# A change to a kernel

A Trainium2 kernel in raw Bass. Each change is traced through the code before it is run; then its result is given, and at the end why.

## The inputs

From the reference program:

~~~python
kernel_name = 'mk_early_fusion_d1_tok_img4096_r4_e81023'
~~~

The reference program's inputs, by name, type and shape:

~~~text
x: float32 [16, 128, 64, 2]
txt: float32 [16, 32, 1024]
L0_tok_log_dt: float32 [128]
L0_tok_B: float32 [128, 64, 2]
L0_tok_inv_A_real: float32 [128, 64]
L0_tok_A_imag: float32 [128, 64]
L0_attn_Wq: float32 [1024, 1024]
L0_attn_Wk: float32 [1024, 256]
L0_attn_Wv: float32 [1024, 256]
L0_attn_Wo: float32 [1024, 1024]
L0_ffn_weight: float32 [1024, 1024]
L0_ffn_bias: float32 [1024]
L0_ffn_gate_w: float32 [8, 1024]
L0_ffn_in_channel_scale: float32 [8, 1024]
L0_ffn_out_channel_scale: float32 [8, 1024]
~~~

## The kernel

This version passes the check below. Parts that the changes do not touch are left out, as marked.

~~~python
import concourse.bass as bass
from concourse import mybir
from contextlib import ExitStack
import numpy as np
F32 = mybir.dt.float32
F16 = mybir.dt.float16
BF16 = mybir.dt.bfloat16
I32 = mybir.dt.int32
ALU = mybir.AluOpType
ACT = mybir.ActivationFunctionType
AX = mybir.AxisListType
P = 128
# ... lines 13 to 20 left out
HC = 8
def s4d_block(nc, par_d, xr_d, xi_d, digit_d, phase_d, h_d):
    with ExitStack() as ctx:
        def sb(name, shape, dt=F32):
            return ctx.enter_context(nc.sbuf_tensor(name, shape, dt))
        def sem(name):
            return ctx.enter_context(nc.semaphore(name))
# ... lines 28 to 51 left out
        ps = [[ctx.enter_context(nc.psum_tensor(f"s4_ps{s}{b}", [P, 4, P], F32)) for b in range(2)] for s in range(2)]
        loaded, loaded_x = sem("s4_loaded"), sem("s4_loaded_x")
        chain = sem("s4_chain")
        expo_in, expo_out = sem("s4_expo_in"), sem("s4_expo_out")
        low_amp = sem("s4_low_amp")
        trig_in, trig_out = sem("s4_trig_in"), sem("s4_trig_out")
        y_ready, low_product = sem("s4_y_ready"), sem("s4_low_product")
        whole_ready, ang_rounded, ang_in, ang_out = sem("s4_whole_ready"), sem("s4_ang_rounded"), sem("s4_ang_in"), sem("s4_ang_out")
        gr_ready, gi_ready, g_ready, low_ready = sem("s4_gr_ready"), sem("s4_gi_ready"), sem("s4_g_ready"), sem("s4_low_ready")
        multiplied, copied = sem("s4_multiplied"), sem("s4_copied")
        stored = sem("s4_stored")
# ... lines 63 to 80 left out
        def _(dve):
# ... lines 82 to 161 left out
            v.tensor_scalar(y1[MODES:P, :, :], a[MODES:P], -1.0, None, ALU.mult).then_inc(y_ready, 1)
            dve.wait_ge(y_ready, 1)
            dve.wait_ge(loaded_x, 32)
            def angle(q, s):
                dve.wait_ge(whole_ready, q + 1)
                dve.wait_ge(low_ready, q + 1)
                v.tensor_scalar(ang[:, s], whole[:, :, :], phase[:, 0:1], ROUND, ALU.add, ALU.add).then_inc(ang_rounded, 1)
                dve.wait_ge(ang_rounded, q + 1)
                v.scalar_tensor_tensor(ang[:, s], ang[:, s], ROUND, whole[:, :, :], ALU.subtract, ALU.subtract).then_inc(ang_in, 1)
            def operands(q, s):
# ... lines 172 to 177 left out
                v.tensor_tensor(g1[:, s], g1[:, s], g2[:, s], ALU.add).then_inc(g_ready, 1)
# ... lines 179 to 189 left out
        def _(pool):
# ... lines 191 to 196 left out
            pool.wait_ge(y_ready, 1)
# ... lines 198 to 209 left out
        def _(act):
# ... lines 211 to 231 left out
            def copy_out(q, s):
                act.wait_ge(multiplied, q + 1 + FREE)
                for b in range(2):
                    last = s_.copy(hall[:, :, bass.ds(q * HC + 4 * b, 4)], ps[s][b][:, :, :].rearrange("p h c -> p c h"))
                last.then_inc(copied, 1)
            sines(0, 0)
            with act.Fori(0, NCHUNK // 2 - 1) as it:
# ... lines 239 to 245 left out
        def _(pe):
            with pe.Fori(0, NCHUNK // 2) as it:
                for s in range(2):
# ... lines 249 to 251 left out
                    for k in range(HC):
                        last = nc.tensor.matmul(ps[s][k // 4][:, k % 4, :], lowp[:, s, k, :],
                                                g1[:, s, k].rearrange("p i c -> p (i c)"), start=True, stop=True)
                    last.then_inc(multiplied, 1)
DIM, T, NPAIR, KB = 1024, 320, 8, 8
NQ, NKV, HD = 32, 8, 32
EXPERTS = 8
EPS = 1e-5
XS = 32.0
SHIFT = 4096.0
# ... lines 262 to 271 stand in the diff
class Step:
    def __init__(self, p, back=True, front=True):
        self.p, self.q, self.back, self.front = p, p + 1, back, front
    def use(self, name):
        at = USES.index(name)
        b = at % BANKS
        here = [n for k, n in enumerate(USES) if k < at and k % BANKS == b]
        front_uses = sum(USES.index(n) % BANKS == b for n in FRONT)
# ... lines 280 to 284 left out
def rest(nc, D, h_d, out_d):
    with ExitStack() as ctx:
        def sb(name, shape, dt=F32):
            return ctx.enter_context(nc.sbuf_tensor(name, shape, dt))
        def sem(name):
            return ctx.enter_context(nc.semaphore(name))
        wqk = sb("wqk", [P, 2, KB, QKB * 256], F16)
# ... lines 292 to 300 left out
        ident = sb("ident", [P, P])
# ... lines 302 to 310 left out
def weights_block(nc, D, W):
    with ExitStack() as ctx:
        def sb(name, shape, dt=F32):
            return ctx.enter_context(nc.sbuf_tensor(name, shape, dt))
        def sem(name):
            return ctx.enter_context(nc.semaphore(name))
# ... lines 317 to 329 left out
        ld_c, ld_kv, ld_o, ld_f, ld_e = (sem(f"wl_{name}") for name in ("const", "wkv", "wo", "wf", "experts"))
        ld_q = [sem("wl_wq0"), sem("wl_wq1")]
        mxq = sb("wl_largest_q", [P, 2])
        chain, mx_ready, all_ready = sem("wl_chain"), sem("wl_mx"), sem("wl_all")
        sc_ready, hi_ready, lo_ready, sign_ready = sem("wl_scale"), sem("wl_hi"), sem("wl_lo"), sem("wl_sign")
# ... lines 335 to 358 left out
        def _(act):
            def hi(dst, src, k):
                nc.scalar.activation(dst, src, ACT.Copy, scale=scale[:, k:k + 1]).then_inc(hi_ready, 1)
# ... lines 362 to 375 left out
        def _(dve):
# ... lines 377 to 384 left out
            def scales(cols):
                link(v.tensor_scalar(mxa[:, cols], mxa[:, cols], 1e-30, 1e30, ALU.max, ALU.min))
                link(v.tensor_scalar(inv[:, cols].bitcast(I32), mxa[:, cols].bitcast(I32), 0x7F800000, None, ALU.bitwise_and))
                v.tensor_scalar(scale[:, cols].bitcast(I32), inv[:, cols].bitcast(I32), -1.0, float(254 << 23), ALU.mult, ALU.add).then_inc(sc_ready, 1)
# ... lines 389 to 405 left out
            largest(6, rawe[:, 1], slice(0, 32)).then_inc(mx_ready, 1)
            dve.wait_ge(ld_c, 64)
            v.tensor_copy(W["ident"][:, :], emask[:, 0:P])
# ... lines 409 to 445 left out
def pairs_block(nc, D, h_d, out_d, W):
    with ExitStack() as ctx:
        def sb(name, shape, dt=F32):
            return ctx.enter_context(nc.sbuf_tensor(name, shape, dt))
        def sem(name):
            return ctx.enter_context(nc.semaphore(name))
        wqk, wv, wo, wf, wg, experts, fac, bias = (W[n] for n in ("wqk", "wv", "wo", "wf", "wg", "experts", "fac", "bias"))
        cosT, sinT, ident, ident16, identb, maskA, maskB, maskK, avg, consts = (
            W[n] for n in ("cosT", "sinT", "ident", "ident16", "identb", "maskA", "maskB", "maskK", "avg", "consts"))
        xc = sb("xc", [P, KB, T])
        x1 = sb("x1", [P, 2, KB, T], F16)
        x2 = sb("x2", [P, 2, KB, T], F16)
        x1sq = x1[:, :, :, :].rearrange("p a k t -> p (a k t)").bitcast(F32).rearrange("p (k t) -> p k t", k=KB)
# ... lines 459 to 462 left out
        rt = sb("rt", [P, 2, 2, 2, T], F16)
        pf = sb("pf", [P, 3, 512])
        ph = sb("ph", [P, 2, 3, 512], F16)
        prod = pf[:, :, :].rearrange("p a c -> p (a c)")[:, 0:4 * T].rearrange("p (a t) -> p a t", a=4)
        rot = ph[:, :, :, :].rearrange("p a b c -> p (a b c)").bitcast(F32)[:, 0:4 * T].rearrange("p (s a t) -> p s a t", s=2, a=2)
        vv = sb("vv", [P, 2, 3, NKV, HD + 1], F16)
        att = sb("att", [P, 10, NKV, HD])
# ... lines 470 to 473 left out
        mt = rt[0:NQ, :, :, :, :].rearrange("p a b c t -> p (a b c t)")[:, 0:1024].rearrange("p (a c) -> p a c", a=2)
        sums = sb("sums", [P, T])
# ... lines 476 to 484 left out
        h_loaded, res_loaded, stored = sem("h_loaded"), sem("res_loaded"), sem("stored")
        stacked = [sem(f"stacked{j}") for j in range(QKB)]
        rows_loaded = sem("rows_loaded")
        pj_full = [sem(f"pj_full{b}") for b in range(BANKS)]
        pj_free = [sem(f"pj_free{b}") for b in range(BANKS)]
        sa_full = [sem(f"sa_full{b}") for b in range(3)]
        sa_free = [sem(f"sa_free{b}") for b in range(3)]
        dchain, achain = {"front": sem("dchain_front"), "back": sem("dchain_back")}, {i: sem(f"achain{i}") for i in (1, 2)}
        init = sem("init")
        sum_ready, squared, rough, norm_ready, hi_made, x_ready = (
            {i: sem(f"{name}{i}") for i in (1, 2)} for name in ("sum_ready", "squared", "rough", "norm_ready", "hi_made", "x_ready"))
        rot_ready, rot_hi, rope_ready = sem("rot_ready"), sem("rot_hi"), sem("rope_ready")
        v_hi, qb_ready = sem("v_hi"), sem("qb_ready")
# ... lines 498 to 503 stand in the diff
        block = ctx.enter_context(nc.Block())
        def full(eng, name, s):
            b, n = s.use(name)
            eng.wait_ge(pj_full[b], n + 1)
            return pj[b]
        def read(eng, name, s):
            b, n = s.use(name)
            eng.wait_ge(pj_free[b], n + 1 + CREDIT)
        def free(name):
            return pj_free[USES.index(name) % BANKS]
        def steps(eng, program):
            program(Step(-1, back=False))
            with eng.Fori(0, NPAIR - 1) as p:
                program(Step(p))
            program(Step(NPAIR - 1, front=False))
        BB = [slice(256, 288), slice(288, 320)]
        AB = [A0, A1]
        @block.sync
        def _(sp):
            def step(s):
                p, q = s.p, s.q
                if s.front and s.back:
                    sp.wait_ge(y_ready, KB * p + CREDIT)
                if s.front:
                    sp.dma_start(xc[:, :, 0:256], h_d[q, :, :, :, :].rearrange("j i b h -> j i (b h)")).then_inc(h_loaded, 16)
                    sp.dma_start(xc[:, :, 256:320], D["txt"][q, :, :, :]).then_inc(h_loaded, 16)
                if s.back:
                    sp.wait_ge(stored, 16 * p + CREDIT)
                    sp.dma_start(h2[:, :, 0:256], h_d[p, :, :, :, :].rearrange("j i b h -> j i (b h)")).then_inc(res_loaded, 16)
                    sp.dma_start(h2[:, :, 256:320], D["txt"][p, :, :, :]).then_inc(res_loaded, 16)
                if s.front:
                    for n, j in enumerate((4, 0, 1, 2, 3)):
                        sp.wait_ge(rope_ready, QKB * q + n + 1)
                        parts = (0, 1, 0) if j == 4 else (0, 0, 1)
                        for g, hl in enumerate(parts):
                            for ab in range(2):
                                r = 32 * g + 16 * ab
                                dst = ks[r:r + 16, :, :] if j == 4 else qs[r:r + 16, 8 * j:8 * j + 8, :]
                                sp.dma_start(dst, rt[:, n % 2, ab, hl, :]).then_inc(stacked[n], 16)
                    read(sp, "maxT", s)
                    for hl in range(2):
                        sp.dma_start(qs[96 + hl:97 + hl, :, 0:256], mt[:, hl, 0:256]).then_inc(rows_loaded, 16)
                        for b in range(2):
                            sp.dma_start(qs[96 + hl:97 + hl, :, BB[b]].rearrange("p (k h) q -> p k h q", h=4),
                                         mt[0:NKV, hl, 256 + 128 * b:384 + 128 * b].rearrange("p (h q) -> p h q", h=4)).then_inc(rows_loaded, 16)
                if s.back:
                    sp.wait_ge(f_done, KB * (p + 1))
                    sp.dma_start(out_d[p, :, :, :], h2[:, :, :]).then_inc(stored, 16)
            steps(sp, step)
            sp.wait_ge(stored, 16 * NPAIR + CREDIT)
        @block.tensor
        def _(pe):
            mm = nc.tensor.matmul
            def bank(name, s):
                b, n = s.use(name)
                pe.wait_ge(pj_free[b], n + CREDIT)
                return pj[b], pj_full[b]
            def split_product(out, w_hi, w_lo, x, cols=slice(0, T)):
                for k in range(KB):
                    mm(out, w_hi(k), x[:, 0, k, cols], start=(k == 0), stop=False)
                    mm(out, w_hi(k), x[:, 1, k, cols], start=False, stop=False)
                    last = mm(out, w_lo(k), x[:, 0, k, cols], start=False, stop=(k == KB - 1))
                return last
            def average(name, s, i, n):
                ps, f = bank(name, s)
                pe.wait_ge(sum_ready[i], 2 * (s.q if i == 1 else s.p) + n)
                mm(ps[:, 0:T], avg[:, :], sums[:, :], start=True, stop=True).then_inc(f, 1)
# ... lines 571 to 576 stand in the diff
                        s_ = sa[b][:, :].rearrange("p (h q) -> p h q", h=4)
                        mm(s_, identb[:, :], maskK[:, 0:P].unsqueeze(1).broadcast_to([P, 4, P]), start=True, stop=False, skip_group_check=True)
                        mm(s_, ks[0:98, kv, AB[b]], qs[0:98, 4 * kv:4 * kv + 4, AB[b]],
                           start=False, stop=True, skip_group_check=True).then_inc(sa_full[b], 1)
                    pe.wait_ge(sa_free[2], 16 * p + 8 + kv + CREDIT)
                    for b in range(2):
# ... lines 583 to 589 left out
                def values(kv):
                    ps, f = bank(f"pv{kv}", s)
                    o = ps[:, 0:330].rearrange("p (n d) -> p n d", n=10)
                    def weighted(n, terms):
                        for i, (sl, c, t) in enumerate(terms):
                            c = slice(c, c + 128)
                            mm(o[:, n, :], ph[:, 0, sl, c], vv[:, 0, t, kv, :], start=(i == 0), stop=False)
                            mm(o[:, n, :], ph[:, 0, sl, c], vv[:, 1, t, kv, :], start=False, stop=False)
                            last = mm(o[:, n, :], ph[:, 1, sl, c], vv[:, 0, t, kv, :], start=False, stop=(i == len(terms) - 1))
                        return last
                    for b in range(2):
                        pe.wait_ge(split_ready[b], NKV * p + kv + 1)
                        for h in range(4):
                            last = weighted(4 * b + h, [(b, 128 * h, b)])
                        last.then_inc(split_used[b], 1)
                    pe.wait_ge(split_ready[2], NKV * p + kv + 1)
                    for b in range(2):
                        last = weighted(8 + b, [(2, 128 * b, b), (2, 256 + 128 * b, 2)])
                    last.then_inc(f, 1)
                def attention():
                    pe.wait_ge(rows_loaded, 96 * (p + 1))
                    scores(0)
                    for kv in range(NKV):
# ... lines 613 to 625 stand in the diff
                            last = nc.tensor.transpose(ps[:, 256 * kh + 128 * b:256 * kh + 128 * b + 128], att[:, 8 + b, 4 * kh:4 * kh + 4, :].rearrange("p k d -> p (k d)"), ident[:, :])
                    last.then_inc(f, 1)
                    read(pe, "atB", s)
                def o_product(m):
                    ps, f = bank(f"o{m}", s)
                    c = slice(128 * m, 128 * m + 128)
                    split_product(ps[:, 0:T], lambda k: wo[:, 0, k, c], lambda k: wo[:, 1, k, c], x2).then_inc(f, 1)
                def qk_product(j):
                    for a in range(2):
                        ps, f = bank(f"qk{j}{'ab'[a]}", s)
                        c = slice(256 * j + 128 * a, 256 * j + 128 * a + 128)
                        split_product(ps[:, 0:T], lambda k: wqk[:, 0, k, c], lambda k: wqk[:, 1, k, c], x1).then_inc(f, 1)
                def v_product(t):
                    if t != 1:
                        ps, f = bank("v01" if t < 2 else "v2", s)
                    else:
                        ps, f = pj[s.use("v01")[0]], pj_full[s.use("v01")[0]]
                    cols = (A0, A1, slice(192, 320))[t]
                    o = ps[:, 256 * (t % 2):256 * (t % 2) + 256]
                    for k in range(KB):
                        mm(o, x1[:, 0, k, cols], wv[:, 0, k, :], start=(k == 0), stop=False)
                        mm(o, x1[:, 0, k, cols], wv[:, 1, k, :], start=False, stop=False)
                        last = mm(o, x1[:, 1, k, cols], wv[:, 0, k, :], start=False, stop=(k == KB - 1))
                    if t >= 1:
                        last.then_inc(f, 1)
                def maxima_scores(kv):
                    if kv % 2 == 0:
                        pe.wait_ge(stacked[kv // 2 + 1], 96 * (q + 1) + CREDIT)
                        pe.wait_ge(qb_ready, 4 * q + kv // 2 + 1)
                    if kv == 0:
                        pe.wait_ge(stacked[0], 96 * (q + 1) + CREDIT)
                    for b in range(2):
                        pe.wait_ge(sa_free[b], 16 * q + kv + CREDIT)
                        s = sa[b][:, :].rearrange("p (h k) -> p h k", h=4)
                        mm(s, identb[:, :], maskA[:, :].unsqueeze(1).broadcast_to([P, 4, P]), start=True, stop=False, skip_group_check=True)
                        for h in range(4):
                            last = mm(s[:, h, :], qs[0:96, 4 * kv + h, AB[b]], ks[0:96, kv, AB[b]], start=False, stop=(h == 3), skip_group_check=True)
                        last.then_inc(sa_full[b], 1)
                    pe.wait_ge(sa_free[2], 16 * q + kv + CREDIT)
                    s = sa[2][:, 0:320].rearrange("p (b k) -> p b k", b=2)
                    mm(s[:, :, 128:160], identb[:, :], maskB[:, :].unsqueeze(1).broadcast_to([P, 2, 32]), start=True, stop=False, skip_group_check=True)
                    for b in range(2):
                        texts = qb[0:96, b, 4 * kv:4 * kv + 4, :].rearrange("p h q -> p (h q)")
                        mm(s[:, b, 0:128], texts, ks[0:96, kv, AB[b]], start=True, stop=False, skip_group_check=True)
                        last = mm(s[:, b, 128:160], texts, ks[0:96, kv, BB[b]], start=False, stop=(b == 1), skip_group_check=True)
                    last.then_inc(sa_full[2], 1)
                def maxima_by_head():
                    ps, f = bank("maxT", s)
                    for r in range(3):
                        pe.wait_ge(sa_free[r], 16 * q + NKV + CREDIT)
                    for b in range(2):
                        nc.tensor.transpose(ps[0:NQ, 128 * b:128 * b + 128], mxa[:, b].rearrange("p k h -> p (k h)"), ident[:, :])
                    for b in range(2):
                        last = nc.tensor.transpose(ps[0:NKV, 256 + 128 * b:384 + 128 * b], mxb[:, b, :], ident[:, :])
# ... lines 680 to 685 stand in the diff
                        o = ps[0:n, 8 * t:8 * t + 8]
                        for k in range(KB):
                            mm(o, x2[:, 0, k, cols], wg[:, 0, k, :], start=(k == 0), stop=False)
                            mm(o, x2[:, 0, k, cols], wg[:, 1, k, :], start=False, stop=False)
                            last = mm(o, x2[:, 1, k, cols], wg[:, 0, k, :], start=False, stop=(k == KB - 1))
                    last.then_inc(f, 1)
                def routing_by_expert():
                    ps, f = bank("routT", s)
                    pe.wait_ge(rout_ready, p + 1)
                    pt = ps[0:32, 0:160].bitcast(F16)
                    for t, cols in enumerate((A0, A1, BT)):
                        n = 64 if t == 2 else P
                        last = nc.tensor.transpose(pt[:, cols], rr[0:n, t, :, :].rearrange("p a e -> p (a e)"), ident16[0:n, 0:n])
                    last.then_inc(f, 1)
                    read(pe, "routT", s)
                def in_scale(m):
                    ps, f = bank(f"in{m}", s)
                    mm(ps[:, 0:T], experts[:, 0, 128 * m:128 * m + 128], rT[:, :], start=True, stop=True).then_inc(f, 1)
                def ffn_product(m):
                    c = slice(128 * m, 128 * m + 128)
                    ps, f = bank(f"os{m}", s)
                    mm(ps[:, 0:T], experts[:, 1, c], rT[:, :], start=True, stop=True).then_inc(f, 1)
                    ps, f = bank(f"f{m}", s)
                    if m == 0:
                        pe.wait_ge(y_ready, KB * (p + 1) + CREDIT)
                    for k in range(KB):
                        mm(ps[:, 0:T], wf[:, k, c], x2[:, 0, k, :], start=(k == 0), stop=False)
                        last = mm(ps[:, 0:T], wf[:, k, c], x2[:, 1, k, :], start=False, stop=(k == KB - 1))
# ... lines 714 to 722 stand in the diff
                        o_product(m)
                if s.front:
                    pe.wait_ge(x_ready[1], q + 1)
                    qk_product(4)
                if s.back:
                    average("mean2", s, 2, 1)
                if s.front:
                    qk_product(0)
                    qk_product(1)
                if s.back:
# ... lines 733 to 748 stand in the diff
                    for m in range(4, KB):
                        in_scale(m)
                if s.front:
# ... lines 752 to 760 stand in the diff
                    if s.back:
                        ffn_product(m)
            steps(pe, step)
        @block.scalar
        def _(act):
            A = nc.scalar.activation
            nc.scalar.preload_act_table_set("natural_log_exp_and_others")
            def step(s):
                p, q = s.p, s.q
                def squares(i, x, sq):
                    read(act, f"mean{i}", s)
# ... lines 772 to 777 left out
                def high(i, pair, x, dst):
                    act.wait_ge(norm_ready[i], pair + 1)
                    A(dst[:, 0], x, ACT.Copy).then_inc(hi_made[i], 1)
                def rope_hi(n):
                    act.wait_ge(rot_ready, QKB * q + n + 1)
                    if n >= 2:
                        act.wait_ge(stacked[n - 2], 96 * (q + 1) + CREDIT)
                    else:
                        act.wait_ge(stacked[4 - n], 96 * q + CREDIT)
                    A(rt[:, n % 2, :, 0, :], rot[:, n % 2], ACT.Copy).then_inc(rot_hi, 1)
# ... lines 788 to 791 left out
                def y_high(m):
                    read(act, f"in{m}", s)
                    A(x2[:, 0, m, :], xc[:, m, :], ACT.Copy).then_inc(y_hi, 1)
                def attention():
                    for kv in range(NKV):
                        for r in range(3):
                            act.wait_ge(sa_full[r], 16 * p + 8 + kv + 1)
                            if kv >= 1:
                                act.wait_ge(split_ready[r], NKV * p + kv)
                            A(pf[:, r, :], sa[r][:, :], ACT.Exp, scale=fac[:, 0:1]).then_inc(sa_free[r], 1)
# ... lines 802 to 804 left out
                        A(ph[:, 0, 2, :], pf[:, 2, :], ACT.Copy).then_inc(split_hi[2], 1)
                    for kh in range(2):
                        for b in range(2):
                            ps = full(act, f"atA{kh}{b}", s)
                            A(x2[:, 0, 4 * kh:4 * kh + 4, AB[b]], ps[:, :].rearrange("p (h q) -> p h q", h=4), ACT.Copy).then_inc(at_hi, 1)
                    ps = full(act, "atB", s)
                    for kh in range(2):
                        A(x2[:, 0, 4 * kh:4 * kh + 4, BT].rearrange("p h (b q) -> p b h q", b=2),
                          ps[:, 256 * kh:256 * kh + 256].rearrange("p (b h q) -> p b h q", b=2, h=4), ACT.Copy).then_inc(at_hi, 1)
                if s.back:
                    attention()
                if s.front:
                    squares(1, xc[:, :, :], x1sq)
                    rough_rstd(1, q)
                    high(1, q, xc[:, :, :], x1)
                    rope_hi(0)
                if s.back:
                    squares(2, xc[:, :, :], x2sq)
                if s.front:
                    rope_hi(1)
                    rope_hi(2)
                if s.back:
                    rough_rstd(2, p)
# ... lines 828 to 837 stand in the diff
                    v_high(0)
                    v_high(1)
                if s.back:
                    for m in range(4, KB):
                        y_high(m)
                if s.front:
# ... lines 844 to 850 left out
            steps(act, step)
        @block.gpsimd
        def _(pool):
            g = nc.gpsimd
            for s in (*pj_free, *sa_free, stored, y_ready, *stacked):
                pool.sem_inc(s, CREDIT)
            g.memset(ks[96:98, :, :], SHIFT).then_inc(init, 1)
# ... lines 858 to 871 stand in the diff
                n_own = {"front": 0, "back": 0}
                def own(part, ins):
                    n_own[part] += 1
                    ins.then_inc(dchain[part], 1)
                    dve.wait_ge(dchain[part], OWN[part] * (q if part == "front" else p) + n_own[part])
                def channel_sums(i, src):
                    v.tensor_reduce(sums[:, :], src.rearrange("p k t -> p t k"), AX.X, ALU.add).then_inc(sum_ready[i], 1)
                def centre(i, src, x):
                    ps = full(dve, f"mean{i}", s)
                    v.tensor_tensor(x, src, ps[:, 0:T].unsqueeze(1).broadcast_to([P, KB, T]), ALU.subtract).then_inc(free(f"mean{i}"), 1)
                def square_sums(i, pair, sq):
                    dve.wait_ge(squared[i], pair + 1)
                    channel_sums(i, sq)
                def normalise(i, pair, x):
# ... lines 886 to 888 left out
                    own(part, v.tensor_tensor(sums[:, :], rstd[:, :], rstd[:, :], ALU.mult))
                    v.scalar_tensor_tensor(nt[:, :], ps[:, 0:T], EPS, sums[:, :], ALU.add, ALU.mult).then_inc(free(f"var{i}"), 1)
                    read(dve, f"var{i}", s)
                    own(part, v.tensor_scalar(nt[:, :], nt[:, :], -0.5, 1.5, ALU.mult, ALU.add))
                    own(part, v.tensor_tensor(rstd[:, :], rstd[:, :], nt[:, :], ALU.mult))
                    v.scalar_tensor_tensor(x, x, XS, rstd[:, :].unsqueeze(1).broadcast_to([P, KB, T]),
# ... lines 895 to 908 stand in the diff
                    v.tensor_tensor(prod[:, 2], pa[:, 0:T], sinT[:, :], ALU.mult).then_inc(free(f"qk{j}a"), 1)
# ... lines 910 to 918 stand in the diff
                def v_low(t):
                    ps = full(dve, "v01" if t < 2 else "v2", s)
                    dve.wait_ge(v_hi, 3 * q + (2 if t < 2 else 3))
                    lo = v.scalar_tensor_tensor(vv[:, 1, t, :, 0:HD], ps[:, 256 * (t % 2):256 * (t % 2) + 256].rearrange("p (k d) -> p k d", k=NKV),
                                                1.0 / XS, vv[:, 0, t, :, 0:HD], ALU.mult, ALU.subtract)
                    if t >= 1:
                        lo.then_inc(free("v01" if t == 1 else "v2"), 1)
                def maxima(kv):
# ... lines 927 to 931 left out
                def maxima_split():
                    ps = full(dve, "maxT", s)
                    areas = ((NQ, slice(0, 256)), (NKV, slice(256, 512)))
                    for rows, cols in areas:
                        own("front", v.tensor_scalar(mt[0:rows, 0, cols], ps[0:rows, cols], -1.0 / SHIFT, None, ALU.mult))
                    for rows, cols in areas:
                        lo = v.scalar_tensor_tensor(mt[0:rows, 1, cols], ps[0:rows, cols], -1.0 / SHIFT, mt[0:rows, 0, cols], ALU.mult, ALU.subtract)
                    lo.then_inc(free("maxT"), 1)
                def attention_out(kv):
                    ps = full(dve, f"pv{kv}", s)
                    o = ps[:, 0:330].rearrange("p (n d) -> p n d", n=10)
                    own("back", v.reciprocal(rsum[:, :].unsqueeze(2), o[:, :, HD:HD + 1]))
                    v.tensor_tensor(att[:, :, kv, :], o[:, :, 0:HD], rsum[:, :].unsqueeze(2).broadcast_to([P, 10, HD]), ALU.mult).then_inc(free(f"pv{kv}"), 1)
                def attention():
                    for kv in range(NKV):
                        for r in range(2):
                            dve.wait_ge(sa_free[r], 16 * p + 8 + kv + 1 + CREDIT)
                            if kv >= 1:
                                dve.wait_ge(split_used[r], NKV * p + kv)
                            v.tensor_copy(ph[:, 0, r, :], pf[:, r, :]).then_inc(split_hi[r], 1)
                            dve.wait_ge(split_hi[r], NKV * p + kv + 1)
# ... lines 953 to 960 stand in the diff
                                        x2[:, 0, 4 * kh:4 * kh + 4, AB[b]], ALU.subtract).then_inc(free(f"atA{kh}{b}"), 1)
                    ps = full(dve, "atB", s)
                    dve.wait_ge(at_hi, 6 * (p + 1))
                    for kh in range(2):
                        lo = v.tensor_tensor(x2[:, 1, 4 * kh:4 * kh + 4, BT].rearrange("p h (b q) -> p b h q", b=2),
                                             ps[:, 256 * kh:256 * kh + 256].rearrange("p (b h q) -> p b h q", b=2, h=4),
                                             x2[:, 0, 4 * kh:4 * kh + 4, BT].rearrange("p h (b q) -> p b h q", b=2), ALU.subtract)
                    lo.then_inc(free("atB"), 1)
                def residual(m):
# ... lines 970 to 972 left out
                    v.scalar_tensor_tensor(h2[:, m, :], ps[:, 0:T], fac[:, 1:2], h2[:, m, :], ALU.mult, ALU.add).then_inc(free(f"o{m}"), 1)
                def routing():
                    ps = full(dve, "gate", s)
                    own("back", v.tensor_copy(gl[:, 0:2, :], ps[:, 0:16].rearrange("p (t e) -> p t e", t=2)))
                    v.tensor_copy(gl[0:64, 2, :], ps[0:64, 16:24]).then_inc(free("gate"), 1)
                    read(dve, "gate", s)
                    own("back", v.tensor_reduce(g1[:, :, :], gl[:, :, :], AX.X, ALU.max))
                    v.tensor_tensor(gl[:, :, :], gl[:, :, :], g1[:, :, :].broadcast_to([P, 3, EXPERTS]), ALU.subtract).then_inc(gexp_in, 1)
                    dve.wait_ge(gexp_out, p + 1)
                    own("back", v.tensor_reduce(g1[:, :, :], gl[:, :, :], AX.X, ALU.add))
                    own("back", v.reciprocal(g1[:, :, :], g1[:, :, :]))
                    own("back", v.tensor_tensor(gl[:, :, :], gl[:, :, :], g1[:, :, :].broadcast_to([P, 3, EXPERTS]), ALU.mult))
                    own("back", v.tensor_copy(rr[:, :, 0, :], gl[:, :, :]))
# ... lines 986 to 996 stand in the diff
                def ffn_out(m):
                    read(dve, f"os{m}", s)
                    ps = full(dve, f"f{m}", s)
                    v.tensor_tensor(os_[:, m % 2, :], ps[:, 0:T], os_[:, m % 2, :], ALU.mult).then_inc(free(f"f{m}"), 1)
                    read(dve, f"f{m}", s)
                    v.scalar_tensor_tensor(h2[:, m, :], os_[:, m % 2, :], bias[:, m:m + 1], h2[:, m, :], ALU.add, ALU.add).then_inc(f_done, 1)
                def back(part, *args):
                    if s.back:
                        part(*args)
                def front(part, *args):
                    if s.front:
                        part(*args)
# ... lines 1009 to 1023 stand in the diff
                back(residual, 7)
                if s.back:
                    read(dve, "o7", s)
                back(channel_sums, 2, h2[:, :, :])
# ... lines 1028 to 1068 stand in the diff
                assert not s.back or n_own["back"] == OWN["back"], n_own
            steps(dve, step)
def fusion_kernel(nc, D, out_d):
    h_d = nc.dram_tensor("tok_result", (NPAIR, P, IH, 2, HEADS), F32, kind="Internal").ap()
    s4d_block(nc, D["par"], D["xr"], D["xi"], D["digit"], D["phase"], h_d)
    rest(nc, D, h_d, out_d)
def kernel(x, txt, L0_tok_log_dt, L0_tok_B, L0_tok_inv_A_real, L0_tok_A_imag, L0_attn_Wq, L0_attn_Wk, L0_attn_Wv,
# ... lines 1076 to 1092 left out
    arrays["txt"] = txt.reshape(NPAIR, 2, 32, KB, P).transpose(0, 4, 3, 1, 2).reshape(NPAIR, P, KB, 64)
# ... lines 1094 to 1098 left out
    g, hh, kv, d = np.meshgrid(np.arange(2), np.arange(4), np.arange(4), np.arange(HD), indexing="ij")
# ... lines 1100 to 1138 left out
~~~

## The check

Each version is built for the chip and then run in the instruction-level simulator with its race detector on. The run must end, and the outputs must be finite and agree with the reference within bounds. A version can fail by a data race, a semaphore race, a deadlock, NaN or inf, wrong values, a read of memory that it has not written, or a refusal by the build. The simulator fills memory that was never written with NaN and refuses most reads of bytes that still belong to an earlier tile.

## Change 1, to the kernel above

~~~diff
--- before.py
+++ after.py
@@ -262,10 +262,11 @@
 QKB = 5
 A0, A1, BT = slice(0, 128), slice(128, 256), slice(256, 320)
 FRONT = ["mean1", "var1", *(f"qk{j}{ab}" for j in (4, 0, 1, 2, 3) for ab in "ab"), "v01", "v2", "maxT"]
-USES = ("pv0 pv1 pv2 pv3 pv4 pv5 pv6 pv7 atA00 atA01 atA10 atA11 atB o0 o1 mean1 o2 o3 o4 var1 o5 o6 o7 qk4a qk4b mean2 qk0a qk0b qk1a qk1b var2 "
-        "qk2a qk2b qk3a qk3b gate routT in0 in1 in2 in3 v01 in4 in5 in6 in7 v2 os0 f0 os1 f1 os2 f2 os3 f3 os4 f4 "
-        "os5 f5 maxT os6 f6 os7 f7").split()
+USES = ("pv0 pv1 pv2 pv3 pv4 pv5 pv6 atA00 atA01 pv7 atA10 atA11 atB mean1 o0 o1 o2 o3 o4 var1 o5 o6 o7 qk4a qk4b mean2 qk0a qk0b qk1a qk1b var2 "
+        "qk2a qk2b gate qk3a qk3b routT in0 in1 in2 in3 v01 in4 in5 in6 in7 v2 os0 f0 os1 f1 os2 f2 os3 f3 os4 f4 "
+        "maxT os5 f5 os6 f6 os7 f7").split()
 BANKS = 4
+LOW_DVE = 4
 CREDIT = 1
 assert len(USES) % BANKS == 0
 TURNS = len(USES) // BANKS
@@ -498,6 +499,7 @@
         split_hi, split_ready = ([sem(f"{name}{r}") for r in range(3)] for name in ("split_hi", "split_ready"))
         split_used = [sem("split_used0"), sem("split_used1")]
         at_hi = sem("at_hi")
+        summed, x_ready_pool = sem("summed"), sem("x_ready_pool")
         gexp_in, gexp_out, rout_ready = sem("gexp_in"), sem("gexp_out"), sem("rout_ready")
         y_hi, y_ready = sem("y_hi"), sem("y_ready")
         f_done = sem("f_done")
@@ -571,6 +573,12 @@
             pe.wait_ge(init, 2)
             def step(s):
                 p, q = s.p, s.q
+                def transposes(kh):
+                    for b in range(2):
+                        ps, f = bank(f"atA{kh}{b}", s)
+                        for h in range(4):
+                            last = nc.tensor.transpose(ps[:, 128 * h:128 * h + 128], att[:, 4 * b + h, 4 * kh:4 * kh + 4, :].rearrange("p k d -> p (k d)"), ident[:, :])
+                        last.then_inc(f, 1)
                 def scores(kv):
                     for b in range(2):
                         pe.wait_ge(sa_free[b], 16 * p + 8 + kv + CREDIT)
@@ -613,13 +621,11 @@
                         if kv + 1 < NKV:
                             scores(kv + 1)
                         values(kv)
+                        if kv == NKV - 2:
+                            read(pe, "pv3", s)
+                            transposes(0)
                     read(pe, "pv7", s)
-                    for kh in range(2):
-                        for b in range(2):
-                            ps, f = bank(f"atA{kh}{b}", s)
-                            for h in range(4):
-                                last = nc.tensor.transpose(ps[:, 128 * h:128 * h + 128], att[:, 4 * b + h, 4 * kh:4 * kh + 4, :].rearrange("p k d -> p (k d)"), ident[:, :])
-                            last.then_inc(f, 1)
+                    transposes(1)
                     ps, f = bank("atB", s)
                     for kh in range(2):
                         for b in range(2):
@@ -680,6 +686,7 @@
                     last.then_inc(f, 1)
                 def gate_logits():
                     pe.wait_ge(x_ready[2], p + 1)
+                    pe.wait_ge(x_ready_pool, p + 1)
                     ps, f = bank("gate", s)
                     for t, cols in enumerate((A0, A1, BT)):
                         n = 64 if t == 2 else P
@@ -714,9 +721,9 @@
                     last.then_inc(f, 1)
                 if s.back:
                     attention()
+                if s.front:
+                    average("mean1", s, 1, 1)
                 for m in range(KB):
-                    if s.front and m == 2:
-                        average("mean1", s, 1, 1)
                     if s.front and m == 5:
                         average("var1", s, 1, 2)
                     if s.back:
@@ -733,16 +740,16 @@
                     average("var2", s, 2, 2)
                 if s.front:
                     qk_product(2)
+                if s.back:
+                    gate_logits()
+                if s.front:
                     qk_product(3)
-                if s.back:
-                    gate_logits()
-                if s.front:
-                    maxima_scores(0)
                 if s.back:
                     routing_by_expert()
                     for m in range(4):
                         in_scale(m)
                 if s.front:
+                    maxima_scores(0)
                     v_product(0)
                     v_product(1)
                 if s.back:
@@ -752,9 +759,11 @@
                     v_product(2)
                 for m in range(KB):
                     if s.front:
-                        if m < KB - 1:
-                            maxima_scores(m + 1)
-                        if m == KB - 2:
+                        if m == 0:
+                            maxima_scores(1)
+                        if m < KB - 2:
+                            maxima_scores(m + 2)
+                        if m == KB - 3:
                             read(pe, "v01", s)
                             read(pe, "v2", s)
                             maxima_by_head()
@@ -828,10 +837,12 @@
                     high(2, p, xc[:, :, :], x2)
                 if s.front:
                     rope_hi(3)
-                    rope_hi(4)
                 if s.back:
                     act.wait_ge(gexp_in, p + 1)
                     A(gl[:, :, :], gl[:, :, :], ACT.Exp, scale=fac[:, 2:3]).then_inc(gexp_out, 1)
+                if s.front:
+                    rope_hi(4)
+                if s.back:
                     for m in range(4):
                         y_high(m)
                 if s.front:
@@ -858,14 +869,52 @@
             pool.wait_ge(init, 1)
             g.memset(vv[:, 1], 0.0)
             g.memset(vv[:, 0, :, :, HD:HD + 1], 1.0).then_inc(init, 1)
-            with pool.Fori(0, NPAIR) as p:
+            def step(s):
+                p, q = s.p, s.q
+                if s.front:
+                    pool.wait_ge(h_loaded, 32 * (q + 1))
                 for kv in range(NKV):
-                    pool.wait_ge(split_hi[2], NKV * p + kv + 1)
-                    g.tensor_tensor(ph[:, 1, 2, :], pf[:, 2, :], ph[:, 0, 2, :], ALU.subtract).then_inc(split_ready[2], 1)
+                    if s.front and kv < KB - 1:
+                        if kv >= 1:
+                            pool.wait_ge(summed, (KB - 2) * q + kv)
+                        add = g.tensor_tensor(sums[:, :], xc[:, 0, :] if kv == 0 else sums[:, :], xc[:, kv + 1, :], ALU.add)
+                        add.then_inc(sum_ready[1] if kv == KB - 2 else summed, 1)
+                    if s.back:
+                        pool.wait_ge(split_hi[2], NKV * p + kv + 1)
+                        g.tensor_tensor(ph[:, 1, 2, :], pf[:, 2, :], ph[:, 0, 2, :], ALU.subtract).then_inc(split_ready[2], 1)
+                def rotate(n):
+                    read(pool, f"qk{(4, 0, 1, 2, 3)[n]}b", s)
+                    if n >= 2:
+                        pool.wait_ge(rope_ready, QKB * q + n - 1)
+                    g.tensor_tensor(rot[:, n % 2, 0], prod[:, 0], prod[:, 1], ALU.subtract)
+                    g.tensor_tensor(rot[:, n % 2, 1], prod[:, 2], prod[:, 3], ALU.add).then_inc(rot_ready, 1)
+                def rope_lo(n):
+                    pool.wait_ge(rot_hi, QKB * q + n + 1)
+                    g.tensor_tensor(rt[:, n % 2, :, 1, :], rot[:, n % 2], rt[:, n % 2, :, 0, :], ALU.subtract).then_inc(rope_ready, 1)
+                if s.front:
+                    rotate(0)
+                    rotate(1)
+                    rope_lo(0)
+                    rotate(2)
+                    rope_lo(1)
+                    rotate(3)
+                    rope_lo(2)
+                if s.back:
+                    pool.wait_ge(hi_made[2], p + 1)
+                    g.tensor_tensor(x2[:, 1, LOW_DVE:], xc[:, LOW_DVE:, :], x2[:, 0, LOW_DVE:], ALU.subtract).then_inc(x_ready_pool, 1)
+                if s.front:
+                    rotate(4)
+                    rope_lo(3)
+                    rope_lo(4)
+                if s.back:
+                    for m in range(KB):
+                        pool.wait_ge(y_hi, KB * p + m + 1)
+                        g.tensor_tensor(x2[:, 1, m, :], xc[:, m, :], x2[:, 0, m, :], ALU.subtract).then_inc(y_ready, 1)
+            steps(pool, step)
         @block.vector
         def _(dve):
             v = nc.vector
-            OWN = {"front": 10, "back": 19}
+            OWN = {"front": 5, "back": 19}
             v.memset(gl[:, :, :], 0.0)
             def step(s):
                 p, q = s.p, s.q
@@ -895,14 +944,10 @@
                                            ALU.mult, ALU.mult).then_inc(norm_ready[i], 1)
                 def low(i, pair, x, dst):
                     dve.wait_ge(hi_made[i], pair + 1)
-                    v.tensor_tensor(dst[:, 1], x, dst[:, 0], ALU.subtract).then_inc(x_ready[i], 1)
-                def rope_lo(n):
-                    dve.wait_ge(rot_hi, QKB * q + n + 1)
-                    v.tensor_tensor(rt[:, n % 2, :, 1, :], rot[:, n % 2], rt[:, n % 2, :, 0, :], ALU.subtract).then_inc(rope_ready, 1)
+                    k = slice(0, LOW_DVE if i == 2 else KB)
+                    v.tensor_tensor(dst[:, 1, k], x[:, k], dst[:, 0, k], ALU.subtract).then_inc(x_ready[i], 1)
                 def rope(n, j):
                     pa = full(dve, f"qk{j}a", s)
-                    if n >= 2:
-                        dve.wait_ge(rope_ready, QKB * q + n - 1)
                     if n >= 1:
                         dve.wait_ge(rot_ready, QKB * q + n)
                     v.tensor_tensor(prod[:, 0], pa[:, 0:T], cosT[:, :], ALU.mult)
@@ -910,9 +955,6 @@
                     pb = full(dve, f"qk{j}b", s)
                     v.tensor_tensor(prod[:, 1], pb[:, 0:T], sinT[:, :], ALU.mult)
                     v.tensor_tensor(prod[:, 3], pb[:, 0:T], cosT[:, :], ALU.mult).then_inc(free(f"qk{j}b"), 1)
-                    read(dve, f"qk{j}b", s)
-                    own("front", v.tensor_tensor(rot[:, n % 2, 0], prod[:, 0], prod[:, 1], ALU.subtract))
-                    v.tensor_tensor(rot[:, n % 2, 1], prod[:, 2], prod[:, 3], ALU.add).then_inc(rot_ready, 1)
                 def queries_of_texts(j):
                     dve.wait_ge(stacked[j + 1], 96 * (q + 1) + CREDIT)
                     v.tensor_copy(qb[0:96, :, 8 * j:8 * j + 8, :], qs[0:96, 8 * j:8 * j + 8, BT].rearrange("p h (b q) -> p b h q", b=2)).then_inc(qb_ready, 1)
@@ -953,8 +995,9 @@
                             v.tensor_tensor(ph[:, 1, r, :], pf[:, r, :], ph[:, 0, r, :], ALU.subtract).then_inc(split_ready[r], 1)
                             if r == 0 and kv >= 1:
                                 attention_out(kv - 1)
-                    attention_out(NKV - 1)
                     for n, (kh, b) in enumerate(((0, 0), (0, 1), (1, 0), (1, 1))):
+                        if n == 2:
+                            attention_out(NKV - 1)
                         ps = full(dve, f"atA{kh}{b}", s)
                         dve.wait_ge(at_hi, 6 * p + n + 1)
                         v.tensor_tensor(x2[:, 1, 4 * kh:4 * kh + 4, AB[b]], ps[:, :].rearrange("p (h q) -> p h q", h=4),
@@ -986,11 +1029,9 @@
                     own("back", v.tensor_copy(rr[:, :, 2, :], gl[:, :, :]))
                     own("back", v.tensor_tensor(rr[:, :, 1, :], gl[:, :, :], rr[:, :, 0, :], ALU.subtract))
                     v.tensor_tensor(rr[:, :, 3, :], gl[:, :, :], rr[:, :, 0, :], ALU.subtract).then_inc(rout_ready, 1)
+                def routing_copy():
                     ps = full(dve, "routT", s)
                     v.tensor_copy(rT[:, :], ps[0:32, 0:160].bitcast(F16)).then_inc(free("routT"), 1)
-                def y_lo(m):
-                    dve.wait_ge(y_hi, KB * p + m + 1)
-                    v.tensor_tensor(x2[:, 1, m, :], xc[:, m, :], x2[:, 0, m, :], ALU.subtract).then_inc(y_ready, 1)
                 def scaled_in(m):
                     ps = full(dve, f"in{m}", s)
                     v.tensor_tensor(xc[:, m, :], ps[:, 0:T], xc[:, m, :], ALU.mult).then_inc(free(f"in{m}"), 1)
@@ -1009,15 +1050,14 @@
                 back(attention)
                 if s.front:
                     dve.wait_ge(h_loaded, 32 * (q + 1))
-                front(channel_sums, 1, xc[:, :, :])
+                front(centre, 1, xc[:, :, :], xc[:, :, :])
                 back(residual, 0)
                 back(residual, 1)
-                front(centre, 1, xc[:, :, :], xc[:, :, :])
+                front(square_sums, 1, q, x1sq)
                 back(residual, 2)
-                front(square_sums, 1, q, x1sq)
                 back(residual, 3)
+                front(normalise, 1, q, xc[:, :, :])
                 back(residual, 4)
-                front(normalise, 1, q, xc[:, :, :])
                 back(residual, 5)
                 front(low, 1, q, xc[:, :, :], x1)
                 back(residual, 6)
@@ -1028,41 +1068,33 @@
                 front(rope, 0, 4)
                 back(centre, 2, h2[:, :, :], xc[:, :, :])
                 front(rope, 1, 0)
-                front(rope_lo, 0)
                 back(square_sums, 2, p, x2sq)
                 front(rope, 2, 1)
-                front(rope_lo, 1)
                 back(normalise, 2, p, xc[:, :, :])
                 front(rope, 3, 2)
-                front(rope_lo, 2)
                 back(low, 2, p, xc[:, :, :], x2)
+                back(routing)
                 front(rope, 4, 3)
-                front(rope_lo, 3)
-                front(rope_lo, 4)
+                back(routing_copy)
                 front(queries_of_texts, 0)
-                back(routing)
                 front(queries_of_texts, 1)
                 for m in range(4):
                     back(scaled_in, m)
-                    if m >= 1:
-                        back(y_lo, m - 1)
                 front(maxima, 0)
-                back(y_lo, 3)
                 for m in range(4, KB):
                     if m == KB - 1:
                         front(v_low, 0)
                         front(v_low, 1)
                     back(scaled_in, m)
-                    if m >= 5:
-                        back(y_lo, m - 1)
-                back(y_lo, KB - 1)
                 front(v_low, 2)
                 front(queries_of_texts, 2)
                 front(queries_of_texts, 3)
                 for m in range(KB):
-                    if m < KB - 1:
-                        front(maxima, m + 1)
-                    if m == KB - 2:
+                    if m == 0:
+                        front(maxima, 1)
+                    if m < KB - 2:
+                        front(maxima, m + 2)
+                    if m == KB - 3:
                         front(maxima_split)
                     back(ffn_out, m)
                 assert not s.front or n_own["front"] == OWN["front"], n_own
~~~

### Trace

1. Hunks in order.
- USES is reordered (64 names, 16 turns on 4 `pj` banks); `LOW_DVE = 4`.
- Semaphores `summed`, `x_ready_pool` are added.
- PE: `transposes(kh)`; `transposes(0)` runs after `values(6)`.
- PE: gate waits `x_ready_pool`; mean1 precedes o0; gate precedes qk3; `maxima_scores` shifts; `maxima_by_head` runs at m=5.
- ACT: `rope_hi(4)` follows the gate Exp.
- Pool: channel sums of pair q, `rotate`, `rope_lo`, half of `low(2)`, and the y low parts, touching `sums`, `prod`, `rot`, `rt`, `x2`, `xc`.
- DVE: those parts are removed, OWN front is 5, `routing_copy` is split off, and calls are reordered.

2. USES against PE order. Indices: pv6=6 (bank 2), atA00=7 (3), atA01=8 (0), pv7=9 (1), atA10=10 (2), atA11=11 (3), atB=12 (0), mean1=13 (1), o0=14, var1=19 (3), qk2b=32 (0), gate=33 (1), qk3a=34, routT=36 (0), f4=56, maxT=57 (1), os5=58. PE issues values(0..6), transposes(0), values(7), transposes(1), atB, mean1, o0..o4, var1, o5..; later qk2, gate, qk3, routT, in0..3, v01, in4..7, v2, then os/f, with maxT before os5. Every bank sees its uses in list order.

3. Does `transposes(0)` read `att` too early? It reads kv 0..3. `read(pe, "pv3", s)` waits for the increment on `attention_out(3)`'s write. kv 0, 1, 2 were freed before pv4, pv5, pv6 could take banks 0, 1, 2. The later kv 4..7 writes are other columns. For transposes(1), kv 4 and 5 are covered by atA01 and pv7 taking their banks, kv 6 by atA10 taking bank 2, and kv 7 by `read(pe, "pv7", s)`.

4. Does the new attention tail cycle? DVE does n=0, n=1, then `attention_out(7)`. atA00 and atA01 are issued before values(7), needing only pv3 and pv4 freed. ACT gives `at_hi` after its Exps, none of which needs pv7. values(7) needs pv5's bank and splits made earlier in the DVE loop. atA11 needs atA00 freed, by n=0. No cycle.

5. Pool sums. For kv=0..6, adds are xc0+xc1, then xc2..xc7: six `summed` increments and one `sum_ready[1]`. The wait `(KB - 2) * q + kv` matches: q=0 gives 1..6; q=1 gives 7..12; q=7 gives 43..48. `h_loaded` 32(q+1) waits for both DMAs. SP issues them at the step's start after `y_ready` KB·p+1, which earlier steps supply, so Pool cannot stall attention for ever.

6. Can `sums` still be in use when Pool writes it? For q≥2, the load follows `y_ready` of the previous back pair, hence its in products and the earlier normalise(2). At q=1, the `y_ready` wait is met by credit, but SP has passed `rope_ready` and maxT of pair 0, both after normalise(1). DVE's later channel_sums on pair q needs mean1 full, which is after the PE read. DVE's in-place centring of xc also waits mean1, after all seven Pool adds.

7. `sum_ready[1]` now has two incrementing engines. Pool makes 2q+1; PE waits on it before mean1; DVE's 2q+2 follows centre and squares. Pool's next one follows the next load, which follows that. The increments are totally ordered, so each wait has one possible last increment.

8. `prod`/`rot` handoff. DVE writes prod 0, 2, 1, 3, the last with `free(qk b)`; Pool's `read(pool, ...)` waits for it. Only the last write need signal: the Trainium skill gives the Vector queue as strict FIFO with a pipeline flush after each op. DVE reuses prod after `rot_ready` QKB·q+n. Pool's first rotate op has no increment; the skill gives each Q7 strict FIFO and completion only when all eight are done, so the second covers it. Both work on the same partitions per core, and rope_lo reads `rot` after `rot_hi`.

9. Aliases. `prod` lies in `pf`, `rot` in `ph`. Pool's rotate(0) follows qk4b, issued by PE after all pv products, so `ph` reads are over; `pf[2]` reads by Pool precede `split_ready[2]`, hence pv7. The next attention overwrites them only after `rows_loaded`, which needs maxT and all five `rope_ready`. `rt` low writes follow `rot_hi`, which followed the `stacked` waits. `mt` also lies in `rt`: maxT is after scores(7), whose PE order includes `stacked[4]`.

10. Middle of a step, for a cycle. DVE: rope0, centre2, rope1, squares2, rope2, normalise2, rope3, low2, routing, rope4, routing_copy. Pool: rot0, rot1, lo0, rot2, lo1, rot3, lo2, x2-low, rot4, lo3, lo4, y. ACT: hi0, squares2, hi1, hi2, rough2, high2, hi3, gate Exp, hi4.
- hi2 needs rot2 (rope2, lo0) and `stacked[0]` (lo0): available before normalise2.
- Gate needs `x_ready_pool`: lo2, rot3 and hi_made[2], none depending on routing. Bank 1 needs qk1b, freed by rope2.
- The Exp follows hi3, needing rot3 and `stacked[1]` (lo1): available.
- rope4 needs qk3, which follows gate on PE, with banks from var2 and qk2a freed; routT needs `rout_ready` and qk2b.
- PE's wait on routT needs routing_copy after rope4: available.
- queries 2 and 3 need lo3 and lo4, which Pool does before y. No cycle.

11. `x2` split. Pool writes x2[:,1,4:8], DVE writes 0:4; gate waits on both semaphores. `x2sq` occupies the same bytes, but hi_made[2] follows norm_ready[2], after square_sums. scaled_in's writes to xc follow the gate product, hence Pool's xc read. y low: `y_hi` KB·p+m+1 orders both xc and x2[:,0,m]; PE waits `y_ready` before f0, and SP before reloading xc.

12. Maxima. m=0 runs 1 and 2; m=1..5 run 3..7; DVE mirrors this, with maxima_split at m=5. maxT's bank 1 predecessor is os3, consumed by ffn_out(3). scores(2) waits maxima(1), which DVE runs before ffn_out(0). Pair order holds.

13. Counts and legality. Front OWN loses five rope calls: 10−5=5. Back calls only move. Pool operands are all SBUF; fp32 minus fp16 to fp16 is the form its existing split already has. Slices x2[:,1,4:] and xc[:,4:,:] are both [128,4,320].

14. Lines inside `rough_rstd`, `maxima`, the ACT os copy and part of `Step.use` are left out; nothing printed conflicts with them. Riskiest is Pool's early write of `sums` during attention, closed by `pool.wait_ge(h_loaded, 32 * (q + 1))` and SP's order. No fault was found, so the forecast is a pass, residual risk lying in the detector's view of shared semaphores.

Verdict before the run: it passes the check (chance of passing: 86 in 100).

### Result

The version passed the check.

## Why change 1 passed

A near version deadlocked:

~~~text
DeadlockException: Deadlock detected!
simulate(): machine quiescent with 26 timeline(s) still parked — deadlock:
  core 0 I-2526: parked on SemWait { wait: SyncWait { sync_type: semaphore, id: 179, ant_name: Some("qb_ready"), wait_mode: sem_ge_reg, wait_value: None, wait_reg: Some("PE_tmp_2523") }, receive_overhead_ns: 12 }
  core 0 I-4115: parked on SemWait { wait: SyncWait { sync_type: semaphore, id: 149, ant_name: Some("pj_free1"), wait_mode: sem_ge_reg, wait_value: None, wait_reg: Some("Activation_tmp_4006") }, receive_overhead_ns: 8 }
[cut]
~~~

From that version to this one:

~~~diff
--- before.py
+++ after.py
@@ -745,5 +745,4 @@
                 if s.front:
                     qk_product(3)
-                    maxima_scores(0)
                 if s.back:
                     routing_by_expert()
@@ -751,4 +750,5 @@
                         in_scale(m)
                 if s.front:
+                    maxima_scores(0)
                     v_product(0)
                     v_product(1)
~~~

One break, shown by the near version, is PE's place for `maxima_scores(0)`. It does `pe.wait_ge(qb_ready, 4 * q + kv // 2 + 1)`, and DVE raises `qb_ready` in `queries_of_texts(0)`. That call now stands after `back(routing_copy)`, which waits on `full(dve, "routT", s)`, filled by PE's `routing_by_expert()`. DVE runs these in program order, so the code's rule is that PE must issue `routing_by_expert()` before it waits on `qb_ready`. The passing version does so: `maxima_scores(0)` follows it and the four `in_scale` calls.

The near version put `maxima_scores(0)` right after `qk_product(3)`. In a step with both halves PE then waits for DVE's queries while DVE waits for a `routT` that PE has not issued. The message shows PE's register wait on `qb_ready`. The Activation wait on `pj_free1` is likely `y_high(0)` reading `in0`, whose product comes later on PE. DVE's own wait is not among the printed lines, so its side is likely, read from the code.

The kernel before the change also had `maxima_scores(0)` before `routing_by_expert()`. It was safe there because DVE ran `front(queries_of_texts, 0)` before `back(routing)`, which then still held the `routT` copy.

On a chip. No chip run of this version is shown, and a pass in the simulator leaves that open.

The trace in hindsight. The forecast was right. Step 10 decided it: its order of gate, `rope4`, routT and `routing_copy` is correct. It never took `maxima_scores(0)`'s wait on `qb_ready` against `routing_copy`, the one placement the near version shows to be fatal, so its "No cycle" was true but incomplete.

Step 12 is false in "os3, consumed by ffn_out(3)": `ffn_out` only does `read(dve, f"os{m}", s)`, a wait for os3 to be freed. The consumer stands in left-out lines. Step 4 is incomplete: `values(7)` also waits on `split_ready[2]`, which Pool raises, not the DVE loop.

Step 11's "`x2sq` occupies the same bytes" and step 12's claim that scores(2) waits on maxima(1) rest on left-out lines. The pass settles, in the simulator, step 14's doubt about shared semaphores.

To carry over. When a block with a wait moves on one engine and a helper is split or reordered on another, pair each wait in the moved block (here `qb_ready`) with every wait its producer meets first on its own queue (here `routT`), and check that the first engine issues that one earlier.
